# A change to a kernel

A Trainium2 kernel in raw Bass. Each change is traced through the code before it is run; then its result is given, and at the end why.

## The inputs

From the reference program:

~~~python
kernel_name = 'mk_xattn_seq_d2_seqx_r4_de43a6'
~~~

The reference program's inputs, by name, type and shape:

~~~text
x: float32 [16, 128, 256]
ctx_768: float32 [16, 128, 192]
L0_xattn_ln1_w: float32 [256]
L0_xattn_ln1_b: float32 [256]
L0_xattn_ln2_w: float32 [192]
L0_xattn_ln2_b: float32 [192]
L0_xattn_ln3_w: float32 [256]
L0_xattn_ln3_b: float32 [256]
L0_xattn_Wq: float32 [256, 256]
L0_xattn_Wkv: float32 [192, 512]
L0_xattn_Wproj: float32 [256, 256]
L0_xattn_bproj: float32 [256]
L0_xattn_W1: float32 [256, 1024]
L0_xattn_b1: float32 [1024]
L0_xattn_W2: float32 [1024, 256]
L0_xattn_b2: float32 [256]
L1_xattn_norm_w: float32 [256]
L1_xattn_wq: float32 [256, 256]
L1_xattn_wkv: float32 [192, 512]
L1_xattn_wout: float32 [256, 256]
~~~

## The kernel

This version passes the check below. Parts that the changes do not touch are left out, as marked.

~~~python
import concourse.bass as bass
from concourse import mybir
from contextlib import ExitStack
fp32 = mybir.dt.float32
ALU = mybir.AluOpType
ACT = mybir.ActivationFunctionType
AX = mybir.AxisListType
NB, TOK, C1, C2, H = 16, 128, 256, 192, 16
HD = C1 // H
HID = 4 * C1
KT = C1 // 128
C2B = C2 - 128
NG = 4
GH = H // NG
MH = 128 // HD
VW = HD + 1
HM = HID // 128
NP = NB // 2
EPS = 1e-5
EPS_L2 = 1e-12
STEPS_A = NB + 4
STEPS_C = NB + 5
LOADED = 16
QUARTERS = 4
def known(n):
    return isinstance(n, int)
def ok(tile):
    return not known(tile) or 0 <= tile < NB
def wait(eng, sem, count):
    if not known(count) or count > 0:
        eng.wait_ge(sem, count)
def pipeline(eng, step, steps, peeled=6):
    for s in range(peeled):
        step(s // 2, s % 2)
    with eng.Fori(0, (NB - peeled) // 2) as i:
        for j in range(2):
            step(i + peeled // 2, j)
    for s in range(NB, steps):
        step(s // 2, s % 2)
def build(nc, x, ctx, ln1_w, ln1_b, ln2_w, ln2_b, ln3_w, ln3_b, Wq, Wkv, Wproj, bproj, W1, b1, W2, b2,
          norm_w, wq, wkv, wout, rope, halves, out):
    es = ExitStack()
    with es:
        def sb(name, *shape):
            return es.enter_context(nc.sbuf_tensor(name, list(shape), fp32))
        def ps(name):
            return es.enter_context(nc.psum_tensor(name, [128, 512], fp32))
        def sem(name):
            return es.enter_context(nc.semaphore(name))
# ... lines 50 to 57 left out
        qkT = sb("qkT", 128, 2, 4, TOK)
        kmask = sb("kmask", 128, 2, H, TOK)
        vals = sb("vals", 128, 2, H, VW)
        P = sb("P", 128, NG, 512)
        PT = sb("PT", 128, NG, 512)
# ... lines 63 to 78 left out
        wkv_s = sb("wkv_s", 128, 2, 2 * C1)
        wout_s = sb("wout_s", 128, KT, C1)
# ... lines 81 to 85 left out
        v_bias = sb("v_bias", 128, C1)
        bproj_row = sb("bproj_row", 128, C1)
        b2_row = sb("b2_row", 128, C1)
        halves_t = sb("halves_t", 128, 2)
# ... lines 90 to 96 left out
        rot = sb("rot", 128, 2, 2 * C1)
        rot_sq = sb("rot_sq", 128, 2 * C1)
        norm_sq = sb("norm_sq", 128, 2, 2 * H)
        norm_sq_min = sb("norm_sq_min", 128, 2, 2 * H)
        norm_inv = sb("norm_inv", 128, 2, 2 * H)
        qk_unit = sb("qk_unit", 128, 2 * C1)
        y_out = sb("y_out", 128, 2, C1)
        bank_s = [ps(f"bank_s{n}") for n in range(4)]
        bank_o = ps("bank_o")
        bank_y = ps("bank_y")
        bank_t = ps("bank_t")
        bank_qk = ps("bank_qk")
        in_loaded = [sem(f"in_loaded{j}") for j in range(2)]
        w_att_loaded, w_out_loaded, w_mlp_loaded, w_b1_loaded = sem("w_att"), sem("w_out"), sem("w_mlp"), sem("w_b1")
        const_ready, ident_ready, zero_ready = sem("const_ready"), sem("ident_ready"), sem("zero_ready")
        wide_ready, bias_mm, w_att_ready, w_mlp_ready = sem("wide_ready"), sem("bias_mm"), sem("w_att_ready"), sem("w_mlp_ready")
        def att_sems(n):
            names = ("stats_raw", "stats_ready", "var_ready", "rstd_ready", "norm_done", "in_transposed", "inT_ready",
                     "qk_mm", "qk_ready", "v_mm", "v_ready", "scores", "maxed", "shifted", "exped", "w_transposed",
                     "wT_ready", "av", "oT_ready", "o_back", "recip", "on_ready", "on_transposed", "onT_ready",
                     "proj_mm", "res_ready", "bias_added")
            return {k: sem(f"{n}_{k}") for k in names}
        A, C = att_sems("a"), att_sems("c")
        a_masked, a_masked_pool, c_masked = sem("a_masked"), sem("a_masked_pool"), sem("c_masked")
        c_loaded = [sem(f"c_loaded{j}") for j in range(2)]
        c_stored = [sem(f"c_stored{j}") for j in range(2)]
        c_rope, c_turned, c_rot, c_rot_sq, c_norm_sq, c_norm_min, c_norm_inv, c_unit, c_unit_T = (
            sem(f"c_{k}") for k in ("rope", "turned", "rot", "rot_sq", "norm_sq", "norm_min", "norm_inv", "unit", "unit_T"))
        b_stats_raw, b_stats, b_var, b_rstd, b_norm, b_bias, b_T, b_lnT, b_w1, b_gelu, b_w2, b_x = (
            sem(f"b_{k}") for k in ("stats_raw", "stats", "var", "rstd", "norm", "bias", "T", "lnT", "w1", "gelu", "w2", "x"))
        block = es.enter_context(nc.Block())
        def tile_of(t):
            return x_all[:, bass.ds(t, 1), :].rearrange("p b c -> p (b c)")
        def heads(ap, n=H):
            return ap.rearrange("p (h d) -> p h d", h=n)
        def each(col, n, width):
            return col.unsqueeze(2).broadcast_to([128, n, width])
        def masked(j, quarter, half):
            r = slice(32 * quarter, 32 * quarter + 32)
            first = 2 * quarter + half
            return kmask[r, j, first:H:MH, :], qkT[r, j, 2:4, :], halves_t[r, half:half + 1]
        @block.sync
        def _(sp):
            def load_in(t, j, loaded):
                if loaded is in_loaded:
                    sp.dma_start(tile_of(t), x[bass.ds(t, 1)].rearrange("b p c -> p (b c)")).then_inc(loaded[j], LOADED)
                sp.dma_start(ctx_in[:, j, :], ctx[bass.ds(t, 1)].rearrange("b p c -> p (b c)")).then_inc(loaded[j], LOADED)
            for j in range(2):
                load_in(j, j, in_loaded)
            sp.dma_start(Wkv_s[:, 0, :], Wkv[0:128, :]).then_inc(w_att_loaded, LOADED)
            sp.dma_start(Wkv_s[0:C2B, 1, :], Wkv[128:C2, :]).then_inc(w_att_loaded, LOADED)
            sp.dma_start(Wq_s[:, :, :], Wq.rearrange("(t p) n -> p t n", p=128)).then_inc(w_att_loaded, LOADED)
            sp.dma_start(Wproj_s[:, :, :], Wproj.rearrange("(t p) n -> p t n", p=128)).then_inc(w_out_loaded, LOADED)
            sp.dma_start(bproj_row[:, :], bproj.unsqueeze(0).broadcast_to([128, C1])).then_inc(w_out_loaded, LOADED)
            sp.dma_start(b2_row[:, :], b2.unsqueeze(0).broadcast_to([128, C1])).then_inc(w_out_loaded, LOADED)
            sp.dma_start(W1_s[:, :, :], W1.rearrange("(t p) n -> p t n", p=128)).then_inc(w_mlp_loaded, LOADED)
            sp.dma_start(W2_s[:, :, :], W2.rearrange("(t p) n -> p t n", p=128)).then_inc(w_mlp_loaded, LOADED)
            sp.dma_start(wq_s[:, :, :], wq.rearrange("(t p) n -> p t n", p=128)).then_inc(w_mlp_loaded, LOADED)
            sp.dma_start(wkv_s[:, 0, :], wkv[0:128, :]).then_inc(w_mlp_loaded, LOADED)
            sp.dma_start(wkv_s[0:C2B, 1, :], wkv[128:C2, :]).then_inc(w_mlp_loaded, LOADED)
            sp.dma_start(wout_s[:, :, :], wout.rearrange("(t p) n -> p t n", p=128)).then_inc(w_mlp_loaded, LOADED)
            def step_a(p, j):
                s = 2 * p + j
                if ok(s + 2):
                    sp.wait_ge(A["norm_done"], 2 * s + 2)
                    load_in(s + 2, j, in_loaded)
            def step_c(p, j):
                s = 2 * p + j
                if ok(s + 2):
                    sp.wait_ge(C["in_transposed"], s + 1)
                    load_in(s + 2, j, c_loaded)
                if ok(s - 5):
                    sp.wait_ge(C["res_ready"], s - 4)
                    sp.dma_start(out[bass.ds(s - 5, 1)].rearrange("b p c -> p (b c)"), y_out[:, 1 - j, :])\
                        .then_inc(c_stored[1 - j], LOADED)
            def run(step, steps):
                for s in range(6):
                    step(s // 2, s % 2)
                with sp.Fori(0, (NB - 8) // 2) as i:
                    for j in range(2):
                        step(i + 3, j)
                for s in range(NB - 2, steps):
                    step(s // 2, s % 2)
            run(step_a, STEPS_A)
            sp.wait_ge(A["norm_done"], 2 * NB)
            for j in range(2):
                load_in(j, j, c_loaded)
            run(step_c, STEPS_C)
            for j in range(2):
                sp.wait_ge(c_stored[j], NP * LOADED)
        @block.gpsimd
        def _(pool):
# ... lines 189 to 194 left out
            for j in range(2):
                nc.gpsimd.memset(kmask[:, j, :, :], 0.0).then_inc(zero_ready, 1)
            nc.gpsimd.memset(vals[:, :, :, :], 1.0).then_inc(zero_ready, 1)
            def step_a(p, j):
                t = 2 * p + j
                if ok(t):
                    pool.wait_ge(A["stats_ready"], 2 * t + 2)
                    nc.gpsimd.tensor_tensor(var_eps[:, j, :], mean_var[:, j, 1:4:2], eps_t[:, :], ALU.add)\
                        .then_inc(A["var_ready"], 1)
                    pool.wait_ge(A["var_ready"], t + 1)
                    nc.gpsimd.tensor_tensor(rstd[:, j, :], var_eps[:, j, :], minus_half[:, 0:2], ALU.pow)\
                        .then_inc(A["rstd_ready"], 1)
                if ok(t - 1):
                    pool.wait_ge(A["qk_ready"], t)
                    wait(pool, A["bias_added"], t)
                    if ok(t):
                        pool.wait_ge(A["rstd_ready"], t + 1)
                    for q in range(QUARTERS):
                        o, keys, ones = masked(1 - j, q, 1)
                        last = nc.gpsimd.tensor_tensor(o, keys, ones.unsqueeze(2).broadcast_to([32, KT, TOK]), ALU.mult)
                    last.then_inc(a_masked_pool, 1)
                    pool.wait_ge(a_masked_pool, t)
                if ok(t):
                    pool.wait_ge(A["norm_done"], 2 * t + 2)
                    nc.gpsimd.tensor_tensor(tile_of(t), tile_of(t), bproj_row[:, :], ALU.add)\
                        .then_inc(A["bias_added"], 1)
            pool.wait_ge(const_ready, 2)
            pool.wait_ge(w_out_loaded, 3 * LOADED)
            pool.wait_ge(w_b1_loaded, 6 * LOADED)
            pool.wait_ge(zero_ready, 3)
            pipeline(pool, step_a, STEPS_A)
            def norm_b(p):
                pool.wait_ge(b_stats, 2 * p + 2)
                nc.gpsimd.tensor_tensor(var_eps[:, :, 0], mean_var[:, :, 1], eps_t[:, :], ALU.add).then_inc(b_var, 1)
                pool.wait_ge(b_var, p + 1)
                nc.gpsimd.tensor_tensor(rstd[:, :, 0], var_eps[:, :, 0], minus_half[:, 0:2], ALU.pow).then_inc(b_rstd, 1)
                pool.wait_ge(b_norm, 2 * p + 2)
                for j in range(2):
                    nc.gpsimd.tensor_tensor(tile_of(2 * p + j), tile_of(2 * p + j), b2_row[:, :], ALU.add).then_inc(b_bias, 1)
            norm_b(0)
            with pool.Fori(0, NP - 1) as i:
                norm_b(i + 1)
            def step_c(p, j):
                t = 2 * p + j
                if ok(t):
                    pool.wait_ge(C["stats_ready"], t + 1)
                    nc.gpsimd.tensor_tensor(var_eps[:, j, 0:1], mean_sq[:, j, :], eps_t[:, 0:1], ALU.add)\
                        .then_inc(C["var_ready"], 1)
                    pool.wait_ge(C["var_ready"], t + 1)
                    nc.gpsimd.tensor_tensor(rstd[:, j, 0:1], var_eps[:, j, 0:1], minus_half[:, 0:1], ALU.pow)\
                        .then_inc(C["rstd_ready"], 1)
                if ok(t - 1):
                    pool.wait_ge(c_norm_min, t)
                    nc.gpsimd.tensor_tensor(norm_inv[:, 1 - j, :], norm_sq_min[:, 1 - j, :], minus_half[:, :], ALU.pow)\
                        .then_inc(c_norm_inv, 1)
            pipeline(pool, step_c, STEPS_C)
        @block.scalar
        def _(act):
# ... lines 253 to 261 left out
            act.dma_start(rope_t[:, :, :], rope).then_inc(w_b1_loaded, LOADED)
            act.dma_start(halves_t[:, :], halves).then_inc(w_b1_loaded, LOADED)
            def inputs_T(t, j, S):
                act.wait_ge(S["in_transposed"], t + 1)
                wait(act, S["v_mm"], t - 1)
                nc.scalar.activation(inT[:, j, 0:3, :], bank_t[:, 0:3 * TOK].rearrange("p (a b) -> p a b", a=3), ACT.Copy)\
                    .then_inc(S["inT_ready"], 1)
                nc.scalar.activation(inT[0:C2B, j, 3, :], bank_t[0:C2B, 3 * TOK:], ACT.Copy).then_inc(S["inT_ready"], 1)
            def out_T(f, S):
                act.wait_ge(S["av"], NG * f + NG)
                wait(act, S["o_back"], f)
                nc.scalar.activation(oT[:, :], bank_o[:, :], ACT.Copy).then_inc(S["oT_ready"], 1)
            def on_T(f, S):
                act.wait_ge(S["on_transposed"], f + 1)
                wait(act, S["proj_mm"], f)
                nc.scalar.activation(onT[:, :, :], bank_y[:, 0:C1].rearrange("p (a b) -> p a b", a=KT), ACT.Copy)\
                    .then_inc(S["onT_ready"], 1)
            def step_a(p, j):
                s = 2 * p + j
                a = s - 2
                def exp(g):
                    if ok(a):
                        act.wait_ge(A["shifted"], NG * a + g + 1)
                        nc.scalar.activation(P[:, g, :], P[:, g, :], ACT.Exp, scale=HD ** -0.5).then_inc(A["exped"], 1)
                def weights_T(tile, g):
                    if ok(tile):
                        c = NG * tile + g
                        act.wait_ge(A["w_transposed"], c + 1)
                        wait(act, A["av"], c - 3)
                        nc.scalar.activation(PT[:, g, :], bank_s[2 + g % 2][:, :], ACT.Copy).then_inc(A["wT_ready"], 1)
                if ok(s - 4):
                    on_T(s - 4, A)
# ... lines 294 to 306 left out
            def lnT_b(p, later):
                act.wait_ge(b_T, p + 1)
                if later:
                    act.wait_ge(b_w1, 4 * p)
                nc.scalar.activation(lnT[:, :, :], bank_t[:, :].rearrange("p (a b) -> p a b", a=KT), ACT.Copy)\
                    .then_inc(b_lnT, 1)
            def gelu_b(p, later):
                for u in range(4):
                    act.wait_ge(b_w1, 4 * p + u + 1)
                    if later and u == 0:
                        act.wait_ge(b_w2, 2 * p)
                    for k in range(2):
                        m = 2 * u + k
                        last = nc.scalar.activation(hT[:, m, :], bank_s[u][:, 256 * k:256 * k + 256], ACT.Gelu,
                                                    bias=b1_all[:, m:m + 1])
                    last.then_inc(b_gelu, 1)
# ... lines 323 to 326 left out
                lnT_b(i + 1, True)
                gelu_b(i + 1, True)
            def step_c(p, j):
                s = 2 * p + j
                a = s - 3
                def exp(g):
                    if ok(a):
                        c = NG * a + g
                        act.wait_ge(C["scores"], c + 1)
                        wait(act, C["av"], c - 3)
                        nc.scalar.activation(PT[:, g, :], bank_s[g][:, :], ACT.Exp, scale=HD ** 0.5).then_inc(C["exped"], 1)
                exp(0)
                if ok(a - 1):
                    out_T(a - 1, C)
                exp(1)
                if ok(s - 1):
                    act.wait_ge(c_rot, s)
                    wait(act, c_norm_sq, s - 1)
                    nc.scalar.activation(rot_sq[:, :], rot[:, 1 - j, :], ACT.Square).then_inc(c_rot_sq, 1)
                exp(2)
                if ok(s - 2):
                    act.wait_ge(c_turned, s - 1)
                    wait(act, C["scores"], NG * (s - 3))
                    wait(act, c_masked, s - 2)
                    nc.scalar.activation(qkT[:, j, :, :], bank_qk[:, :].rearrange("p (a b) -> p a b", a=4), ACT.Copy)\
                        .then_inc(c_unit_T, 1)
                if ok(s):
                    inputs_T(s, j, C)
                exp(3)
                if ok(a - 1):
                    on_T(a - 1, C)
            pipeline(act, step_c, STEPS_C)
        @block.tensor
        def _(pe):
            mm = nc.tensor.matmul
            pe.wait_ge(w_att_loaded, 9 * LOADED)
            pe.wait_ge(wide_ready, 2)
            rows = (128, C2B)
            for m in range(KT):
                for k in range(KT):
                    mm(bank_qk[:, m:m + 1], Wq_s[:, k, 128 * m:128 * m + 128], ln_cols[:, 1, k:k + 1],
                       start=k == 0, stop=k == KT - 1)
            for m in range(KT):
# ... lines 370 to 385 left out
            def inputs_T(j, xs, ys, S):
                for k in range(KT):
                    nc.tensor.transpose(bank_t[:, 128 * k:128 * k + 128], xs[:, j, 128 * k:128 * k + 128], ident[:, :])
                nc.tensor.transpose(bank_t[:, 256:384], ys[:, j, 0:128], ident[:, :])
                nc.tensor.transpose(bank_t[0:C2B, 384:512], ys[:, j, 128:C2], ident[:, :]).then_inc(S["in_transposed"], 1)
            def values(j, w, S):
                for k, r in enumerate(rows):
                    last = mm(bank_t[:, 0:C1], inT[0:r, j, 2 + k, :], w[0:r, k, C1:], start=k == 0, stop=k == 1)
                last.then_inc(S["v_mm"], 1)
            def weighted(a, g, j, S):
                if not ok(a):
                    return
                pe.wait_ge(S["wT_ready"] if S is A else S["exped"], NG * a + g + 1)
                if g == 0:
                    pe.wait_ge(S["v_ready"], a + 1)
                    wait(pe, S["oT_ready"], a)
                for r in range(GH):
                    last = mm(bank_o[32 * r:32 * r + VW, 128 * g:128 * g + 128], vals[:, j, GH * g + r, :],
                              PT[:, g, 128 * r:128 * r + 128], start=True, stop=True)
                last.then_inc(S["av"], 1)
            def back(f, S):
                if ok(f):
                    pe.wait_ge(S["oT_ready"], f + 1)
                    wait(pe, S["res_ready"], f)
                    for g in range(NG):
                        last = nc.tensor.transpose(bank_y[:, 128 * g:128 * g + 128], oT[:, 128 * g:128 * g + 128], ident[:, :])
                    last.then_inc(S["o_back"], 1)
            def normed_T(f, S):
                if ok(f):
                    pe.wait_ge(S["on_ready"], f + 1)
                    for k in range(KT):
                        last = nc.tensor.transpose(bank_y[:, 128 * k:128 * k + 128], on[:, 128 * k:128 * k + 128], ident[:, :])
                    last.then_inc(S["on_transposed"], 1)
            def project(f, w, S):
                if ok(f):
                    pe.wait_ge(S["onT_ready"], f + 1)
                    for k in range(KT):
                        last = mm(bank_y[:, 0:C1], onT[:, k, :], w[:, k, :], start=k == 0, stop=k == KT - 1)
                    last.then_inc(S["proj_mm"], 1)
            def step_a(p, j):
                s = 2 * p + j
                a, i = s - 2, 1 - j
                def score(g):
                    if ok(a):
                        c = NG * a + g
                        if g == 0:
                            pe.wait_ge(A["qk_ready"], a + 1)
                            pe.wait_ge(a_masked, a + 1)
                            pe.wait_ge(a_masked_pool, a + 1)
                        wait(pe, A["shifted"], c - 1)
                        mm(bank_s[g % 2][:, :], qkT[:, j, g // 2, :], kmask[:, j, GH * g:GH * g + GH, :],
                           start=True, stop=True).then_inc(A["scores"], 1)
                def weights_T(tile, g):
                    if ok(tile):
                        c = NG * tile + g
                        pe.wait_ge(A["exped"], c + 1)
                        wait(pe, A["wT_ready"], c - 1)
                        for r in range(GH):
                            last = nc.tensor.transpose(bank_s[2 + g % 2][:, 128 * r:128 * r + 128],
                                                       P[:, g, 128 * r:128 * r + 128], ident[:, :])
                        last.then_inc(A["w_transposed"], 1)
# ... lines 447 to 449 left out
                if ok(s - 1):
                    pe.wait_ge(A["inT_ready"], 2 * s)
                    wait(pe, A["qk_ready"], s - 1)
                    for m in range(KT):
# ... lines 454 to 468 left out
                if ok(s):
                    pe.wait_ge(A["norm_done"], 2 * s + 2)
                    wait(pe, A["v_ready"], s - 1)
                    inputs_T(j, xn, yn, A)
                weights_T(a, 0)
# ... lines 474 to 476 left out
                if ok(s - 1):
                    wait(pe, A["inT_ready"], 2 * s + 2 if ok(s) else 2 * s)
                    values(i, Wkv_s, A)
                back(a - 1, A)
                weighted(a, 0, j, A)
            pe.wait_ge(w_out_loaded, 3 * LOADED)
            pipeline(pe, step_a, STEPS_A)
            pe.wait_ge(A["v_ready"], NB)
            pe.wait_ge(A["shifted"], NG * NB)
            pe.wait_ge(A["wT_ready"], NG * NB)
            pe.wait_ge(A["oT_ready"], NB)
            pe.wait_ge(A["res_ready"], NB)
            def turn_b(p):
                pe.wait_ge(b_norm, 2 * p + 2)
                for k in range(KT):
                    for j in range(2):
                        n = 2 * k + j
                        last = nc.tensor.transpose(bank_t[:, 128 * n:128 * n + 128], xn[:, j, 128 * k:128 * k + 128], ident[:, :])
                last.then_inc(b_T, 1)
            def up_b(p, later):
                pe.wait_ge(b_lnT, p + 1)
                for u in range(4):
                    if later:
                        pe.wait_ge(b_gelu, 4 * p + u - 3)
                    for m in (2 * u, 2 * u + 1):
                        for k in range(KT):
                            last = mm(bank_s[u][:, 256 * (m % 2):256 * (m % 2) + 256], W1_s[:, k, 128 * m:128 * m + 128],
                                      lnT[:, k, :], start=k == 0, stop=k == KT - 1)
                    last.then_inc(b_w1, 1)
            def down_b(p, later):
                for j, bank in enumerate((bank_o, bank_y)):
                    if later:
                        pe.wait_ge(b_x, 2 * p + j - 1)
                    for m in range(HM):
                        if j == 0 and m % 2 == 0:
                            pe.wait_ge(b_gelu, 4 * p + m // 2 + 1)
                        last = mm(bank[:, 0:C1], hT[:, m, 128 * j:128 * j + 128], W2_s[:, m, :], start=m == 0, stop=m == HM - 1)
                    last.then_inc(b_w2, 1)
# ... lines 515 to 523 left out
            down_b(NP - 1, True)
            pe.wait_ge(b_x, NB)
            pe.wait_ge(b_gelu, 4 * NP)
            def step_c(p, j):
                s = 2 * p + j
                a, i = s - 3, 1 - j
                def score(g):
                    if ok(a):
                        c = NG * a + g
                        if g == 0:
                            pe.wait_ge(c_unit_T, a + 1)
                            pe.wait_ge(c_masked, a + 1)
                        wait(pe, C["exped"], c - 3)
                        for r in range(GH):
                            last = mm(bank_s[g][:, 128 * r:128 * r + 128], kmask[:, i, GH * g + r, :], qkT[:, i, g // 2, :],
                                      start=True, stop=True)
                        last.then_inc(C["scores"], 1)
                score(0)
                project(s - 5, wout_s, C)
                weighted(a - 1, 3, j, C)
                if ok(s - 1):
                    pe.wait_ge(C["inT_ready"], 2 * s)
                    wait(pe, c_unit_T, s - 2)
                    for k in range(KT):
                        mm(bank_qk[:, 0:C1], inT[:, i, k, :], wq_s[:, k, :], start=k == 0, stop=k == KT - 1)
                    for k, r in enumerate(rows):
                        last = mm(bank_qk[:, C1:], inT[0:r, i, 2 + k, :], wkv_s[0:r, k, 0:C1], start=k == 0, stop=k == 1)
                    last.then_inc(C["qk_mm"], 1)
                score(1)
                if ok(s - 2):
                    wait(pe, C["inT_ready"], 2 * s if ok(s - 1) else 2 * s - 2)
                    values(j, wkv_s, C)
                weighted(a, 0, i, C)
                back(a - 1, C)
                if ok(s - 2):
                    pe.wait_ge(c_unit, s - 1)
                    wait(pe, c_rope, 2 * s if ok(s - 1) else 2 * s - 2)
                    for n in range(4):
                        last = nc.tensor.transpose(bank_qk[:, 128 * n:128 * n + 128], qk_unit[:, 128 * n:128 * n + 128], ident[:, :])
                    last.then_inc(c_turned, 1)
                score(2)
                weighted(a, 1, i, C)
                if ok(s):
                    pe.wait_ge(C["norm_done"], s + 1)
                    pe.wait_ge(c_loaded[j], LOADED * (p + 1))
                    wait(pe, C["v_ready"], s - 1)
                    inputs_T(j, xn, ctx_in, C)
                score(3)
                normed_T(a - 1, C)
                weighted(a, 2, i, C)
            pipeline(pe, step_c, STEPS_C)
        @block.vector
        def _(dve):
# ... lines 577 to 582 left out
            dve.wait_ge(bias_mm, 1)
            v.tensor_copy(qk_bias[:, :], bank_qk[:, 0:4]).then_inc(w_att_ready, 1)
            v.tensor_copy(v_bias[:, :], bank_t[:, 0:C1]).then_inc(w_att_ready, 1)
            for k in range(KT):
                last = v.tensor_scalar(Wq_s[:, k, :], Wq_s[:, k, :], ln_cols[:, 0, k:k + 1], None, ALU.mult)
            last.then_inc(w_att_ready, 1)
            for k, r in enumerate((128, C2B)):
                last = v.tensor_scalar(Wkv_s[0:r, k, :], Wkv_s[0:r, k, :], ln_cols[0:r, 2, k:k + 1], None, ALU.mult)
            last.then_inc(w_att_ready, 1)
            dve.wait_ge(bias_mm, 2)
            v.tensor_tensor(b1_all[:, :], bank_y[:, 0:HM], b1_cols[:, :], ALU.add).then_inc(w_mlp_ready, 1)
            for k in range(KT):
                last = v.tensor_scalar(W1_s[:, k, :], W1_s[:, k, :], ln_cols[:, 4, k:k + 1], None, ALU.mult)
            last.then_inc(w_mlp_ready, 1)
            for k in range(KT):
                last = v.tensor_scalar(wq_s[:, k, :], wq_s[:, k, :], ln_cols[:, 6, k:k + 1], None, ALU.mult)
            last.then_inc(w_mlp_ready, 1)
            def values(t, j, S):
                dve.wait_ge(S["v_mm"], t + 1)
                wait(dve, S["av"], NG * (t - 1))
                if S is A:
                    v.tensor_tensor(vals[:, j, :, 0:HD], heads(bank_t[:, 0:C1]), heads(v_bias[:, :]), ALU.add)\
                        .then_inc(S["v_ready"], 1)
                else:
                    v.tensor_copy(vals[:, j, :, 0:HD], heads(bank_t[:, 0:C1])).then_inc(S["v_ready"], 1)
            def normalise_heads(f, S):
                o = bank_y[:, :].rearrange("p (h d) -> p h d", h=H)
                dve.wait_ge(S["o_back"], f + 1)
                v.reciprocal(row_sums_inv[:, :], o[:, :, HD]).then_inc(S["recip"], 1)
                dve.wait_ge(S["recip"], f + 1)
                wait(dve, S["on_transposed"], f)
                v.tensor_tensor(heads(on[:, :]), o[:, :, 0:HD], each(row_sums_inv[:, :], H, HD), ALU.mult)\
                    .then_inc(S["on_ready"], 1)
            def step_a(p, j):
                s = 2 * p + j
                a, i = s - 2, 1 - j
                def shift(g):
                    if ok(a):
                        c = NG * a + g
                        sc = heads(bank_s[g % 2][:, :], GH)
                        dve.wait_ge(A["scores"], c + 1)
                        v.tensor_reduce(row_max[:, g, :], sc, AX.X, ALU.max).then_inc(A["maxed"], 1)
                        dve.wait_ge(A["maxed"], c + 1)
                        wait(dve, A["w_transposed"], c - 3)
                        v.tensor_tensor(heads(P[:, g, :], GH), sc, each(row_max[:, g, :], GH, TOK), ALU.subtract)\
                            .then_inc(A["shifted"], 1)
                if ok(s):
                    dve.wait_ge(in_loaded[j], 2 * LOADED * (p + 1))
                    v.bn_stats(stats[:, j, 0:6], tile_of(s)).then_inc(A["stats_raw"], 1)
                    v.bn_stats(stats[:, j, 6:12], ctx_in[:, j, :]).then_inc(A["stats_raw"], 1)
                    dve.wait_ge(A["stats_raw"], 2 * s + 2)
                    v.tensor_copy(wait_carrier[:, :], stats[:, j, 0:1])
                    v.bn_aggr(mean_var[:, j, 0:2], stats[:, j, 0:6]).then_inc(A["stats_ready"], 1)
                    v.bn_aggr(mean_var[:, j, 2:4], stats[:, j, 6:12]).then_inc(A["stats_ready"], 1)
                shift(0)
                shift(1)
                if ok(s):
                    dve.wait_ge(A["stats_ready"], 2 * s + 2)
                    dve.wait_ge(A["rstd_ready"], s + 1)
                    wait(dve, A["in_transposed"], s - 1)
                    v.tensor_scalar(xn[:, j, :], tile_of(s), mean_var[:, j, 0:1], rstd[:, j, 0:1],
                                    ALU.subtract, ALU.mult).then_inc(A["norm_done"], 1)
                    v.tensor_scalar(yn[:, j, :], ctx_in[:, j, :], mean_var[:, j, 2:3], rstd[:, j, 1:2],
                                    ALU.subtract, ALU.mult).then_inc(A["norm_done"], 1)
                if ok(s - 1):
                    dve.wait_ge(A["qk_mm"], s)
                    wait(dve, A["scores"], NG * (s - 2))
                    wait(dve, a_masked_pool, s - 2)
                    v.tensor_tensor(qkT[:, i, :, :], bank_qk[:, :].rearrange("p (a b) -> p a b", a=4),
                                    each(qk_bias[:, :], 4, TOK), ALU.add).then_inc(A["qk_ready"], 1)
                    dve.wait_ge(A["qk_ready"], s)
                    for q in range(QUARTERS):
                        o, keys, ones = masked(i, q, 0)
                        last = v.tensor_scalar(o, keys, ones, None, ALU.mult)
                    last.then_inc(a_masked, 1)
                shift(2)
                if ok(s - 4):
                    dve.wait_ge(A["proj_mm"], s - 3)
                    dve.wait_ge(A["bias_added"], s - 3)
                    v.tensor_tensor(tile_of(s - 4), tile_of(s - 4), bank_y[:, 0:C1], ALU.add).then_inc(A["res_ready"], 1)
                shift(3)
                if ok(s - 1):
                    values(s - 1, i, A)
                if ok(a - 1):
                    normalise_heads(a - 1, A)
            dve.wait_ge(w_att_ready, 4)
            dve.wait_ge(zero_ready, 3)
            pipeline(dve, step_a, STEPS_A)
            dve.wait_ge(A["res_ready"], NB)
            dve.wait_ge(A["in_transposed"], NB)
            def norm_b(p, later):
                for j in range(2):
                    v.bn_stats(stats[:, j, 0:6], tile_of(2 * p + j)).then_inc(b_stats_raw, 1)
                dve.wait_ge(b_stats_raw, 2 * p + 2)
                v.tensor_copy(wait_carrier[:, :], stats[:, 0, 0:1])
# ... lines 678 to 683 left out
                for j in range(2):
                    v.tensor_scalar(xn[:, j, :], tile_of(2 * p + j), mean_var[:, j, 0:1], rstd[:, j, 0:1],
                                    ALU.subtract, ALU.mult).then_inc(b_norm, 1)
            def res_b(p):
                for j, bank in enumerate((bank_o, bank_y)):
                    dve.wait_ge(b_w2, 2 * p + j + 1)
                    dve.wait_ge(b_bias, 2 * p + j + 1)
                    v.tensor_tensor(tile_of(2 * p + j), tile_of(2 * p + j), bank[:, 0:C1], ALU.add).then_inc(b_x, 1)
            norm_b(0, False)
            with dve.Fori(0, NP - 1) as i:
                norm_b(i + 1, True)
                res_b(i)
            res_b(NP - 1)
            dve.wait_ge(b_x, NB)
            dve.wait_ge(b_T, NP)
            def step_c(p, j):
                s = 2 * p + j
                i = 1 - j
                if ok(s):
                    v.scalar_tensor_tensor(x_sq[:, :], tile_of(s), 1.0 / C1, tile_of(s), ALU.mult, ALU.mult,
                                           accum_out=mean_sq[:, j, :]).then_inc(C["stats_ready"], 1)
                if ok(s - 5):
                    dve.wait_ge(C["proj_mm"], s - 4)
                    wait(dve, c_stored[i], LOADED * (p - 2 if j else p - 3))
                    v.tensor_tensor(y_out[:, i, :], tile_of(s - 5), bank_y[:, 0:C1], ALU.add).then_inc(C["res_ready"], 1)
                if ok(s - 1):
                    dve.wait_ge(C["qk_mm"], s)
                    cos = rope_t[:, 0, :].unsqueeze(1).broadcast_to([128, 2 * H, HD])
                    sin = rope_t[:, 1, :].rearrange("p (s d) -> p s d", s=2).unsqueeze(1).broadcast_to([128, 2 * H, 2, HD // 2])
                    swapped = bank_qk[:, :].rearrange("p (h s d) -> p h s d", s=2, d=HD // 2)[:, :, ::-1, :]
                    v.tensor_tensor(heads(rot_a[:, :], 2 * H), heads(bank_qk[:, :], 2 * H), cos, ALU.mult).then_inc(c_rope, 1)
                    v.tensor_tensor(rot_b[:, :].rearrange("p (h s d) -> p h s d", s=2, d=HD // 2), swapped, sin, ALU.mult)\
                        .then_inc(c_rope, 1)
                    dve.wait_ge(c_rope, 2 * s)
                    v.tensor_tensor(rot[:, i, :], rot_a[:, :], rot_b[:, :], ALU.add).then_inc(c_rot, 1)
                if ok(s):
                    dve.wait_ge(C["stats_ready"], s + 1)
                    dve.wait_ge(C["rstd_ready"], s + 1)
                    wait(dve, C["in_transposed"], s - 1)
                    v.tensor_scalar(xn[:, j, :], tile_of(s), rstd[:, j, 0:1], None, ALU.mult).then_inc(C["norm_done"], 1)
                if ok(s - 2):
                    dve.wait_ge(c_norm_inv, s - 1)
                    wait(dve, c_turned, s - 2)
                    v.tensor_tensor(heads(qk_unit[:, :], 2 * H), heads(rot[:, j, :], 2 * H),
                                    each(norm_inv[:, j, :], 2 * H, HD), ALU.mult).then_inc(c_unit, 1)
                if ok(s - 1):
                    dve.wait_ge(c_rot_sq, s)
                    v.tensor_reduce(norm_sq[:, i, :], heads(rot_sq[:, :], 2 * H), AX.X, ALU.add).then_inc(c_norm_sq, 1)
                    dve.wait_ge(c_norm_sq, s)
                    v.tensor_scalar(norm_sq_min[:, i, :], norm_sq[:, i, :], EPS_L2 ** 2, None, ALU.max).then_inc(c_norm_min, 1)
                if ok(s - 2):
                    values(s - 2, j, C)
                    dve.wait_ge(c_unit_T, s - 1)
                    for q in range(QUARTERS):
                        for half in range(2):
                            o, keys, ones = masked(j, q, half)
                            last = v.tensor_scalar(o, keys, ones, None, ALU.mult)
                    last.then_inc(c_masked, 1)
                if ok(s - 4):
                    normalise_heads(s - 4, C)
            pipeline(dve, step_c, STEPS_C, peeled=8)
_INS = ['x', 'ctx_768', 'L0_xattn_ln1_w', 'L0_xattn_ln1_b', 'L0_xattn_ln2_w', 'L0_xattn_ln2_b', 'L0_xattn_ln3_w',
        'L0_xattn_ln3_b', 'L0_xattn_Wq', 'L0_xattn_Wkv', 'L0_xattn_Wproj', 'L0_xattn_bproj', 'L0_xattn_W1',
        'L0_xattn_b1', 'L0_xattn_W2', 'L0_xattn_b2', 'L1_xattn_norm_w', 'L1_xattn_wq', 'L1_xattn_wkv', 'L1_xattn_wout']
def kernel(**inputs):
    import numpy as np
    import concourse.bacc as bacc
    from concourse.bass_utils import run_bass_kernel_spmd
    nc = bacc.Bacc("TRN2", target_bir_lowering=False, num_devices=1)
    arrays, args = {}, []
    for name in _INS:
        a = np.ascontiguousarray(inputs[name])
        arrays[f"in_{name}"] = a
        args.append(nc.dram_tensor(f"in_{name}", a.shape, mybir.dt.from_np(a.dtype), kind="ExternalInput").ap())
    inv_freq = 1.0 / 10000.0 ** (np.arange(0, HD, 2, dtype=np.float32) / HD)
    angles = np.einsum('i,j->ij', np.arange(TOK, dtype=np.float32), inv_freq)
    rope = np.stack([np.cos(np.concatenate([angles, angles], -1)),
                     np.concatenate([-np.sin(angles), np.sin(angles)], -1)], 1).astype(np.float32)
    arrays["in_rope"] = rope
    args.append(nc.dram_tensor("in_rope", rope.shape, fp32, kind="ExternalInput").ap())
    halves = np.repeat(np.tile(np.eye(2, dtype=np.float32), (4, 1)), HD, 0)
    arrays["in_halves"] = halves
    args.append(nc.dram_tensor("in_halves", halves.shape, fp32, kind="ExternalInput").ap())
    out = nc.dram_tensor("out_0", (NB, TOK, C1), fp32, kind="ExternalOutput").ap()
# ... lines 768 to 771 left out
~~~

## The check

Each version is built for the chip and then run in the instruction-level simulator with its race detector on. The run must end, and the outputs must be finite and agree with the reference within bounds. A version can fail by a data race, a semaphore race, a deadlock, NaN or inf, wrong values, a read of memory that it has not written, or a refusal by the build. The simulator fills memory that was never written with NaN and refuses most reads of bytes that still belong to an earlier tile.

## Change 1, to the kernel above

~~~diff
--- before.py
+++ after.py
@@ -117,7 +117,7 @@
                      "proj_mm", "res_ready", "bias_added")
             return {k: sem(f"{n}_{k}") for k in names}
         A, C = att_sems("a"), att_sems("c")
-        a_masked, a_masked_pool, c_masked = sem("a_masked"), sem("a_masked_pool"), sem("c_masked")
+        a_masked, a_masked_pool, c_masked, c_masked_act = (sem(k) for k in ("a_masked", "a_masked_pool", "c_masked", "c_masked_act"))
         c_loaded = [sem(f"c_loaded{j}") for j in range(2)]
         c_stored = [sem(f"c_stored{j}") for j in range(2)]
         c_rope, c_turned, c_rot, c_rot_sq, c_norm_sq, c_norm_min, c_norm_inv, c_unit, c_unit_T = (
@@ -131,10 +131,12 @@
             return ap.rearrange("p (h d) -> p h d", h=n)
         def each(col, n, width):
             return col.unsqueeze(2).broadcast_to([128, n, width])
-        def masked(j, quarter, half):
+        def masked(j, quarter, half, keys):
             r = slice(32 * quarter, 32 * quarter + 32)
             first = 2 * quarter + half
-            return kmask[r, j, first:H:MH, :], qkT[r, j, 2:4, :], halves_t[r, half:half + 1]
+            return kmask[r, j, first:H:MH, :], keys[r], halves_t[r, half:half + 1]
+        def turned_keys():
+            return bank_qk[:, C1:].rearrange("p (a b) -> p a b", a=KT)
         @block.sync
         def _(sp):
             def load_in(t, j, loaded):
@@ -210,7 +212,7 @@
                     if ok(t):
                         pool.wait_ge(A["rstd_ready"], t + 1)
                     for q in range(QUARTERS):
-                        o, keys, ones = masked(1 - j, q, 1)
+                        o, keys, ones = masked(1 - j, q, 1, qkT[:, 1 - j, 2:4, :])
                         last = nc.gpsimd.tensor_tensor(o, keys, ones.unsqueeze(2).broadcast_to([32, KT, TOK]), ALU.mult)
                     last.then_inc(a_masked_pool, 1)
                     pool.wait_ge(a_masked_pool, t)
@@ -336,20 +338,23 @@
                         wait(act, C["av"], c - 3)
                         nc.scalar.activation(PT[:, g, :], bank_s[g][:, :], ACT.Exp, scale=HD ** 0.5).then_inc(C["exped"], 1)
                 exp(0)
+                if ok(s - 1):
+                    act.wait_ge(c_rot, s)
+                    wait(act, c_norm_sq, s - 1)
+                    nc.scalar.activation(rot_sq[:, :], rot[:, 1 - j, :], ACT.Square).then_inc(c_rot_sq, 1)
                 if ok(a - 1):
                     out_T(a - 1, C)
                 exp(1)
-                if ok(s - 1):
-                    act.wait_ge(c_rot, s)
-                    wait(act, c_norm_sq, s - 1)
-                    nc.scalar.activation(rot_sq[:, :], rot[:, 1 - j, :], ACT.Square).then_inc(c_rot_sq, 1)
-                exp(2)
                 if ok(s - 2):
                     act.wait_ge(c_turned, s - 1)
                     wait(act, C["scores"], NG * (s - 3))
-                    wait(act, c_masked, s - 2)
-                    nc.scalar.activation(qkT[:, j, :, :], bank_qk[:, :].rearrange("p (a b) -> p a b", a=4), ACT.Copy)\
+                    nc.scalar.activation(qkT[:, j, 0:2, :], bank_qk[:, 0:C1].rearrange("p (a b) -> p a b", a=KT), ACT.Copy)\
                         .then_inc(c_unit_T, 1)
+                    for q in range(QUARTERS):
+                        o, keys, ones = masked(j, q, 1, turned_keys())
+                        last = nc.scalar.activation(o, keys, ACT.Copy, scale=ones)
+                    last.then_inc(c_masked_act, 1)
+                exp(2)
                 if ok(s):
                     inputs_T(s, j, C)
                 exp(3)
@@ -533,34 +538,37 @@
                         if g == 0:
                             pe.wait_ge(c_unit_T, a + 1)
                             pe.wait_ge(c_masked, a + 1)
+                            pe.wait_ge(c_masked_act, a + 1)
                         wait(pe, C["exped"], c - 3)
                         for r in range(GH):
                             last = mm(bank_s[g][:, 128 * r:128 * r + 128], kmask[:, i, GH * g + r, :], qkT[:, i, g // 2, :],
                                       start=True, stop=True)
                         last.then_inc(C["scores"], 1)
-                score(0)
-                project(s - 5, wout_s, C)
-                weighted(a - 1, 3, j, C)
                 if ok(s - 1):
                     pe.wait_ge(C["inT_ready"], 2 * s)
                     wait(pe, c_unit_T, s - 2)
+                    wait(pe, c_masked, s - 2)
+                    wait(pe, c_masked_act, s - 2)
                     for k in range(KT):
                         mm(bank_qk[:, 0:C1], inT[:, i, k, :], wq_s[:, k, :], start=k == 0, stop=k == KT - 1)
                     for k, r in enumerate(rows):
                         last = mm(bank_qk[:, C1:], inT[0:r, i, 2 + k, :], wkv_s[0:r, k, 0:C1], start=k == 0, stop=k == 1)
                     last.then_inc(C["qk_mm"], 1)
+                score(0)
+                project(s - 5, wout_s, C)
+                weighted(a - 1, 3, j, C)
                 score(1)
-                if ok(s - 2):
-                    wait(pe, C["inT_ready"], 2 * s if ok(s - 1) else 2 * s - 2)
-                    values(j, wkv_s, C)
-                weighted(a, 0, i, C)
-                back(a - 1, C)
                 if ok(s - 2):
                     pe.wait_ge(c_unit, s - 1)
                     wait(pe, c_rope, 2 * s if ok(s - 1) else 2 * s - 2)
                     for n in range(4):
                         last = nc.tensor.transpose(bank_qk[:, 128 * n:128 * n + 128], qk_unit[:, 128 * n:128 * n + 128], ident[:, :])
                     last.then_inc(c_turned, 1)
+                weighted(a, 0, i, C)
+                back(a - 1, C)
+                if ok(s - 2):
+                    wait(pe, C["inT_ready"], 2 * s if ok(s - 1) else 2 * s - 2)
+                    values(j, wkv_s, C)
                 score(2)
                 weighted(a, 1, i, C)
                 if ok(s):
@@ -652,7 +660,7 @@
                                     each(qk_bias[:, :], 4, TOK), ALU.add).then_inc(A["qk_ready"], 1)
                     dve.wait_ge(A["qk_ready"], s)
                     for q in range(QUARTERS):
-                        o, keys, ones = masked(i, q, 0)
+                        o, keys, ones = masked(i, q, 0, qkT[:, i, 2:4, :])
                         last = v.tensor_scalar(o, keys, ones, None, ALU.mult)
                     last.then_inc(a_masked, 1)
                 shift(2)
@@ -702,10 +710,6 @@
                 if ok(s):
                     v.scalar_tensor_tensor(x_sq[:, :], tile_of(s), 1.0 / C1, tile_of(s), ALU.mult, ALU.mult,
                                            accum_out=mean_sq[:, j, :]).then_inc(C["stats_ready"], 1)
-                if ok(s - 5):
-                    dve.wait_ge(C["proj_mm"], s - 4)
-                    wait(dve, c_stored[i], LOADED * (p - 2 if j else p - 3))
-                    v.tensor_tensor(y_out[:, i, :], tile_of(s - 5), bank_y[:, 0:C1], ALU.add).then_inc(C["res_ready"], 1)
                 if ok(s - 1):
                     dve.wait_ge(C["qk_mm"], s)
                     cos = rope_t[:, 0, :].unsqueeze(1).broadcast_to([128, 2 * H, HD])
@@ -716,31 +720,36 @@
                         .then_inc(c_rope, 1)
                     dve.wait_ge(c_rope, 2 * s)
                     v.tensor_tensor(rot[:, i, :], rot_a[:, :], rot_b[:, :], ALU.add).then_inc(c_rot, 1)
+                if ok(s - 2):
+                    dve.wait_ge(c_norm_inv, s - 1)
+                    wait(dve, c_turned, s - 2)
+                    v.tensor_tensor(heads(qk_unit[:, :], 2 * H), heads(rot[:, j, :], 2 * H),
+                                    each(norm_inv[:, j, :], 2 * H, HD), ALU.mult).then_inc(c_unit, 1)
+                if ok(s - 1):
+                    dve.wait_ge(c_rot_sq, s)
+                    v.tensor_reduce(norm_sq[:, i, :], heads(rot_sq[:, :], 2 * H), AX.X, ALU.add).then_inc(c_norm_sq, 1)
+                    dve.wait_ge(c_norm_sq, s)
+                    v.tensor_scalar(norm_sq_min[:, i, :], norm_sq[:, i, :], EPS_L2 ** 2, None, ALU.max).then_inc(c_norm_min, 1)
+                if ok(s - 5):
+                    dve.wait_ge(C["proj_mm"], s - 4)
+                    wait(dve, c_stored[i], LOADED * (p - 2 if j else p - 3))
+                    v.tensor_tensor(y_out[:, i, :], tile_of(s - 5), bank_y[:, 0:C1], ALU.add).then_inc(C["res_ready"], 1)
                 if ok(s):
                     dve.wait_ge(C["stats_ready"], s + 1)
                     dve.wait_ge(C["rstd_ready"], s + 1)
                     wait(dve, C["in_transposed"], s - 1)
                     v.tensor_scalar(xn[:, j, :], tile_of(s), rstd[:, j, 0:1], None, ALU.mult).then_inc(C["norm_done"], 1)
                 if ok(s - 2):
-                    dve.wait_ge(c_norm_inv, s - 1)
-                    wait(dve, c_turned, s - 2)
-                    v.tensor_tensor(heads(qk_unit[:, :], 2 * H), heads(rot[:, j, :], 2 * H),
-                                    each(norm_inv[:, j, :], 2 * H, HD), ALU.mult).then_inc(c_unit, 1)
-                if ok(s - 1):
-                    dve.wait_ge(c_rot_sq, s)
-                    v.tensor_reduce(norm_sq[:, i, :], heads(rot_sq[:, :], 2 * H), AX.X, ALU.add).then_inc(c_norm_sq, 1)
-                    dve.wait_ge(c_norm_sq, s)
-                    v.tensor_scalar(norm_sq_min[:, i, :], norm_sq[:, i, :], EPS_L2 ** 2, None, ALU.max).then_inc(c_norm_min, 1)
-                if ok(s - 2):
-                    values(s - 2, j, C)
-                    dve.wait_ge(c_unit_T, s - 1)
+                    dve.wait_ge(c_turned, s - 1)
+                    wait(dve, C["scores"], NG * (s - 3))
                     for q in range(QUARTERS):
-                        for half in range(2):
-                            o, keys, ones = masked(j, q, half)
-                            last = v.tensor_scalar(o, keys, ones, None, ALU.mult)
+                        o, keys, ones = masked(j, q, 0, turned_keys())
+                        last = v.tensor_scalar(o, keys, ones, None, ALU.mult)
                     last.then_inc(c_masked, 1)
                 if ok(s - 4):
                     normalise_heads(s - 4, C)
+                if ok(s - 2):
+                    values(s - 2, j, C)
             pipeline(dve, step_c, STEPS_C, peeled=8)
 _INS = ['x', 'ctx_768', 'L0_xattn_ln1_w', 'L0_xattn_ln1_b', 'L0_xattn_ln2_w', 'L0_xattn_ln2_b', 'L0_xattn_ln3_w',
         'L0_xattn_ln3_b', 'L0_xattn_Wq', 'L0_xattn_Wkv', 'L0_xattn_Wproj', 'L0_xattn_bproj', 'L0_xattn_W1',
~~~

### Trace

1. The diff, in order.
 - A semaphore `c_masked_act` is added.
 - `masked` takes a `keys` operand. `turned_keys()` is columns 256 to 511 of `bank_qk`.
 - Pool and DVE phase A calls pass `qkT[..., 2:4, :]`.
 - ACT `step_c`: Square moves before `out_T`. The `qkT` copy shrinks to 0:2, loses the `c_masked` wait, precedes `exp(2)`, and gains four masked copies for half 1.
 - PE `step_c`: `score` waits on `c_masked_act`. The q/k matmul moves first with two new waits, and `values` moves after `back`.
 - DVE `step_c`: `y_out` moves later, unit and norm earlier. The half 0 masks read `bank_qk`, and `values` goes last.

2. Phase A operands. `keys[r]` of `qkT[:, j, 2:4, :]` selects the same [32, 2, 128] as before, on Pool and DVE. Phase A behaviour is unchanged.

3. New operand shapes. For q=3, half=1, `first` = 7 and `kmask[96:128, j, 7:16:8, :]` holds heads 7 and 15. `turned_keys()[96:128]` is [32, 2, 128], so the shapes match. ACT may read PSUM, and a per-partition `[32, 1]` scale is an allowed operand. DVE takes one PSUM tensor plus an SBUF pointer scalar, also legal. The semaphore total is near 96, below the 256 on the core, of which some are reserved.

4. Who writes `halves_t` before ACT reads it? ACT's DMA increments `w_b1_loaded`, and Pool waits for 6*16. Pool then produces `a_masked_pool`, PE waits on it before `scores`, DVE makes `shifted`, and ACT waits on that. The load is thus ordered through the chain before phase C.

5. Do the half writes overlap? DVE writes heads 2q and 2q+8; ACT writes 2q+1 and 2q+9. They are disjoint, and the other positions keep the zeros of the memset. Phase A used the same positions. At s=2, both wait for `c_turned` 1, which PE posts after its phase A scores, so the old reads are finished.

6. Reuse of `kmask` and `qkT`. At s=8, tile 6 goes to slot 0, last used by tile 4. ACT and DVE wait for scores 4*5=20, which covers tiles 0 to 4. PE score(0) at s=9 waits for 7 on `c_unit_T`, `c_masked` and `c_masked_act`, covering tile 6. The old `c_masked` wait in ACT protected `qkT[:, j, 2:4]`, which phase C no longer reads or writes.

7. Is `bank_qk` overwritten early? At s=8, PE writes tile 7 after all three counts reach 6, covering the turned tile 5. DVE ropes tile 7 after `qk_mm` 8. PE turns tile 6 only after `c_rope` 16 and `c_unit` 7. At s=17 the rope wait is 32, all sixteen tiles. PE writes against readers are closed.

8. Does the reordered PE queue deadlock? At s=8:
 - The q/k matmul needs `inT_ready` 16 and the tile 5 masks, all from step 7.
 - score(0) for tile 5 then frees exp(0), and `project(3)` uses the step 7 `onT`.
 - DVE ropes and makes unit 6; its `c_norm_inv` 7 comes from `c_norm_min` 7 in DVE step 7.
 - Square needs `c_rot` 8, already posted, and then frees the reduction.
 - `y_out` for tile 3 needs `proj_mm` 4, posted before the turn. PE back(4) then gets `res_ready` 4.
 - `out_T(4)` needs av 20, from `weighted(4, 3)` ahead of the turn.

 No cycle appears in this half.

9. The late DVE `values` at s=8. PE `inputs_T(8)` needs `norm_done` 9 and `v_ready` 7. DVE reaches `values(6)` after the masks, which need `c_turned` 7, and after `normalise_heads(4)`, which needs `o_back` 5 and `on_transposed` 4. PE issues the turn, back(4) and values(6) before `inputs_T(8)`. ACT exp(2) now follows the turned copy, but its consumer `weighted(5, 2)` is at the end of the step. This closes too.

10. First and last trips. At s=0, only stats, norm and `inputs_T` run on the compute engines. At s=1, zero counts are skipped. At s=2, `c_norm_inv` 1 comes from Pool step 1. At s=16, the q/k matmul takes tile 15 with `inT_ready` 32; at s=17, the turn takes tile 15 and values waits for 32. At s=20, DVE adds tile 15 after `proj_mm` 16. Counts agree.

11. Buffers around moved DVE lines. `rot[:, j]` for tile 6 was already seen by Square, whose `c_rot_sq` 7 DVE awaited in step 7, so the unit read is ordered. `rot_sq` is protected by `c_norm_sq`. `bank_y` is protected by `res_ready` before back and `on_ready` before the next transpose. `vals` waits for av 4*(s-3), and `bank_t` is protected by `v_ready`.

12. What separates ACT from DVE on `bank_qk` after the turn? ACT runs `act.wait_ge(c_turned, s - 1)` and reads all of `bank_qk[:, 0:C1]`, then columns 256 to 511 by quadrant. DVE runs `dve.wait_ge(c_turned, s - 1)` and reads columns 256 to 511 by quadrant. Both other waits are the same scores count. DVE does not wait for `c_unit_T` or `c_masked_act`, and ACT no longer waits for `c_masked`. At s=2, both can be released by `c_turned` 1.

13. Are two reads harmless? The Trainium skill's PSUM page says ScalarE and VectorE on one bank and one 32-partition quadrant at the same time raise `PSUM_COLLISION`, reads against reads included, even at disjoint columns. ACT's first copy covers all four quadrants, so any overlapping DVE mask collides. Before the change DVE waited for `c_unit_T` and read SBUF, so that bank had one reader at a time. DVE may arrive later because of its norm work, but ACT also has exp(1) ahead, and nothing fixes the order. Whether the detector reports a pair of reads is the remaining doubt.

14. Weighing. Deadlock, wrong masks and early overwrites are closed by the counts above. The one open fault is the unordered ACT and DVE pair on `bank_qk`, a bank conflict first possible at s=2. The forecast is a race report, with a pass likely if only pairs containing a write are examined.

Verdict before the run: it fails with a data race (chance of passing: 46 in 100).

### Result

The version failed with a data race.

~~~text
PsumBankConflict: PSUM bank conflict (core 0): Activation READ(bank_qk) and the earlier DVE READ(bank_qk) both use PSUM bank 7, partitions 0-31, and nothing orders them: the earlier instruction is DVE instruction #488 and engine Activation is only synchronized with DVE instructions through #484.
Prior Instruction I-3458 : DVE TensorScalarPtr wait:S[c_turned]>=1 out=[dt.float32@kmask_set:[[4096, 32], [1024, 2], [1, 128]]] in=[dt.float32@bank_qk_set+256:[[512, 32], [1, 256]], dt.float32@halves_t_set:[[2, 32], [1, 1]]] op0=AluOpType.mult reverse0=False op1=AluOpType.bypass reverse1=False apply_transpose=False is_tensor_scalar_addr=False is_scalar_tensor_tensor=False is_tensor_tensor_scan=False negate_second_output=False 
Current Instruction I-866 : ACT Activation wait:S[c_turned]>=1 out=[dt.float32@qkT_set:[[1024, 128], [1, 256]]] in=[dt.float32@bank_qk_set:[[512, 128], [1, 256]], 0, 1, 0] func=ActivationFunctionType.Copy  update:S[c_unit_T]++1
~~~

## Trying a fix

Steps 12 and 13 found it: ACT's qkT copy and DVE #488, a half 0 mask, share bank 7, partitions 0-31, both released by c_turned 1; ACT knows DVE only through #484. DVE must wait for c_masked_act, which covers all five ACT reads.

~~~diff
--- before.py
+++ after.py
@@ -742,4 +742,5 @@
                 if ok(s - 2):
                     dve.wait_ge(c_turned, s - 1)
+                    dve.wait_ge(c_masked_act, s - 1)
                     wait(dve, C["scores"], NG * (s - 3))
                     for q in range(QUARTERS):
~~~

The last ACT mask posts c_masked_act s-1, so DVE reads the bank after all ACT reads of that tile. ACT reaches that mask without this step's DVE masks: score(0) needs only the previous c_masked, and rope, unit and y_out precede the new wait. PE's waits on both mask counts protect the next write. At s=17, score(0) supplies them before the turn. The remaining risk is the scaled ACT copy or a hidden second conflict. Chance of passing: 89 in 100.

The patched version passed the check.

The run confirms that the added wait orders the two readers and that no deadlock, second conflict or wrong value follows. The patched version was not run on a chip. It cures the fault and keeps the change's split of the masks. It gives up any overlap of DVE's masks with ACT's copies, even across different quadrants. The `c_turned` wait above it is now redundant. Making ACT wait for DVE's masks instead is an alternative place, which no run tested.

## Why change 1 failed

The deciding rule is in the message and in the Trainium skill's PSUM page: two engines on one bank and quadrant at once collide, reads against reads included. The page adds that colliding readers mostly get wrong data, so overlapping reads would harm a chip (not run). Before the change DVE waited for `c_unit_T` and masked from `qkT` in SBUF, which left ACT as the one reader of the turned tile in the bank.

The trace in hindsight. The forecast of a race report was right. Steps 12 and 13 decided it, the first with the common release of the two readers, the second with the rule for the bank. The recount agrees with the trace: 96 semaphores, scores 20 at s=8, rope counts 16 and 32, and `proj_mm` 16 at s=20. Step 13 left open "Whether the detector reports a pair of reads"; the message settles that it does. The patched version passed, which bears out the trace in naming no second fault. Step 4 rested in part on left-out lines: only two of the DMAs that make up the count of 6*16 on `w_b1_loaded` are printed.

To carry over. When a change moves an engine's operand from an SBUF copy to the PSUM bank that another engine also reads, check that, wherever the two readers touch the same 32-partition quadrant of that bank, they are ordered with each other, as well as with the PE writer, even for disjoint columns.
